# A change to a kernel

A Trainium2 kernel in Tile. Each change is traced through the code before it is run; then its result is given, and at the end why.

## The inputs

From the reference program:

~~~python
kernel_name = 'mk_conv_preact_d4_conv_nchw64_d9e0af'
~~~

The reference program's inputs, by name, type and shape:

~~~text
x: float32 [16, 64, 128, 128]
L0_conv_conv_w: float32 [64, 64]
L2_conv_W: float32 [64, 64, 3, 3]
L2_conv_b: float32 [64]
L3_conv_w_bin: float32 [64, 64, 3, 3]
L3_conv_w1x1: float32 [64, 64, 1, 1]
L3_conv_b1x1: float32 [64]
L3_conv_gamma: float32 [64]
L3_conv_beta: float32 [64]
~~~

## The kernel

This version passes the check below. Parts that the changes do not touch are left out, as marked.

~~~python
from collections import deque
from contextlib import ExitStack
import numpy as np
import concourse.bass as bass
import concourse.tile as tile
from concourse import mybir
from concourse._compat import with_exitstack
F32 = mybir.dt.float32
AF = mybir.ActivationFunctionType
ALU = mybir.AluOpType
AX = mybir.AxisListType
B, C, H, W = 16, 64, 128, 128
P = 128
HW = H * W
HH = H // 2
NP = H // 2
R = 8
NS = HH // R
EARLY = 3
CP = 4
GN_EPS = 1e-5
BN_EPS = 1e-5
TO_SLOTS = [(0, 0, 1, 0), (0, 1, 0, 0), (0, 1, 1, 1), (1, 0, 0, 1), (1, 0, 1, 2), (1, 1, 0, 2)]
TO_PAIRS = [(0, 0, 0, 1), (0, 0, 1, 0), (0, 1, 0, 0), (1, 0, 1, 2), (1, 1, 0, 2), (1, 1, 1, 1)]
PLANE = NP * W
def single(table, n):
    for o in range(2):
        planes = [i for m, i, half, _ in table if (m, half) == (n, o)]
        if len(planes) == 1:
            return o, planes[0]
NAMES = [("I", P), ("same", P), ("all", P), ("gavg", P), ("gmean", P), ("bnavg", P), ("Id", C), ("q", 1),
         ("keep0", 1), ("keep1", 1), ("left", 1), ("right", 1), ("I3", 3 * P), ("lower", 1), ("upper", 1), ("half", 2)]
AT = {}
K_END = 0
# ... lines 35 to 38 left out
    def __init__(self, tc, engine):
        self.tc, self.engine = tc, engine
    def __getattr__(self, name):
        call = getattr(self.engine, name)
        def ordered(*args, **kwargs):
            return self.tc.keep_in_program_order(call(*args, **kwargs))
        return ordered
# ... lines 46 to 49 left out
    def put(name, a):
        k[:, AT[name][0]:AT[name][1]] = a
    same = ch[:, None] == ch[None, :]
# ... lines 53 to 72 left out
def tile_kernel(ctx: ExitStack, tc: tile.TileContext, x, cw_h, w2_t, b2, wbin_t, w1_t, b1, gamma, beta, consts, out):
    nc = tc.nc
    pe, dve, act, sp, pool = (InOrder(tc, e) for e in (nc.tensor, nc.vector, nc.scalar, nc.sync, nc.gpsimd))
    PSUM = bass.MemoryType.PSUM
    cpool = ctx.enter_context(tc.tile_pool(name="cpool", bufs=1))
    dram = ctx.enter_context(tc.tile_pool(name="dram", bufs=1, space=bass.MemoryType.DRAM))
    small = ctx.enter_context(tc.tile_pool(name="small", bufs=4))
    kc = cpool.tile([P, K_END], F32, name="kc")
    def k(name):
        return kc[:, AT[name][0]:AT[name][1]]
    def const(shape, name):
        return cpool.tile(shape, F32, name=name)
    cwh = const([P, C], "cwh")
    b2_sb, b1_sb, gamma_sb, beta_sb = (const([P, 1], n) for n in ("b2_sb", "b1_sb", "gamma_sb", "beta_sb"))
    bn_sum = cpool.tile([P, B * NS], F32, name="bn_sum")
    bn_sq = cpool.tile([P, B * NS], F32, name="bn_sq")
    x2_d = [dram.tile([W + (2 * C + 1) * PLANE], F32, name=f"x2_d{b}") for b in range(B)]
    x3_d = [dram.tile([C * HW], F32, name=f"x3_d{b}") for b in range(B)]
    y_d = [dram.tile([C * HW], F32, name=f"y_d{b}") for b in range(B)]
    def flat(ap):
        return ap.rearrange("p j w -> p (j w)")
    def halves(d, h, r0, n):
        v = d[0:C * HW].rearrange("(c r) -> c r", r=HW)
        return v[:, (h * HH + r0) * W:(h * HH + r0 + n) * W]
    def pairs(d, s):
        return d.rearrange("(c j s w) -> c j s w", j=NP, s=2, w=W)[:, :, s, :]
    def planes(d, shift=0):
        return d[W + shift:W + shift + 2 * C * PLANE].rearrange("(p j w) -> p j w", j=NP, w=W)
    wpool = ctx.enter_context(tc.tile_pool(name="wpool", bufs=1))
    xin = ctx.enter_context(tc.tile_pool(name="xin", bufs=2))
    work = ctx.enter_context(tc.tile_pool(name="work", bufs=2))
    ring = ctx.enter_context(tc.tile_pool(name="ring", bufs=2))
    stp = ctx.enter_context(tc.tile_pool(name="stp", bufs=2))
    ps_two = ctx.enter_context(tc.tile_pool(name="ps_two", bufs=2, space=PSUM))
    ps_one = ctx.enter_context(tc.tile_pool(name="ps_one", bufs=1, space=PSUM))
    ps_po = ctx.enter_context(tc.tile_pool(name="ps_po", bufs=1, space=PSUM))
    ps_g = ctx.enter_context(tc.tile_pool(name="ps_g", bufs=1, space=PSUM))
    ps_sm = ctx.enter_context(tc.tile_pool(name="ps_sm", bufs=1, space=PSUM))
    def sv(name, n=1):
        return small.tile([P, n], F32, tag=name, name=name)
    def cols(o):
        return slice(o * C, (o + 1) * C)
    last = [1]
    def small_product(dst, wt, src):
        for o in (1 - last[0], last[0]):
            pe.matmul(dst[cols(o)], wt[:, cols(o)], src, start=True, stop=True)
        last[0] = o
    bank = ps_sm.tile([P, 512], F32, name="bank")
    turn = [0]
    def sm(n, rows=P):
        if n > 8:
            return bank[0:rows, P:P + n]
        turn[0] = (turn[0] + 1) % 16
        return bank[0:rows, 8 * turn[0]:8 * turn[0] + n]
    xw = wpool.tile([P, W // 2, C + 1, 2], F32, name="xw")
    pool.memset(xw[:, :, C, :], 1.0)
    wb = ring.tile([P, (R + 1) * W + 2], F32, tag="v2", name="wb", bufs=3)
    wb = wb[0:C, 0:9 * C].rearrange("p (y x c) -> p y x c", y=3, x=3)
    w1 = ring.tile([P, R + 2, W], F32, tag="v3", name="w1")[0:C, 0, 0:C]
    sp.dma_start(kc[:, 0:P], consts[:, 0:P])
    pool.dma_start(kc[:, P:K_END], consts[:, P:K_END])
    for t, src in ((wb, wbin_t), (w1, w1_t), (cwh, cw_h)):
        pool.dma_start(t, src)
    junk = wpool.tile([P, R * W], mybir.dt.bfloat16, name="junk")
    wbd = wpool.tile([P, P], F32, name="wbd")
    pool.memset(wbd, 0.0)
    w2 = wpool.tile([P, 3, 3, P], F32, name="w2")
    w3 = wpool.tile([P, 3, 3, P], F32, name="w3")
    pool.memset(w3, 0.0)
    xh = wpool.tile([P, 3, R + 2, W + 2], F32, name="xh")
    pool.memset(xh, 0.0)
    pool.memset(w2, 0.0)
    for t, src in ((b2_sb, b2), (b1_sb, b1), (gamma_sb, gamma), (beta_sb, beta)):
        pool.dma_start(t, src)
    for slot, i, o, ky in TO_SLOTS:
        pool.dma_start(w2[i * C:(i + 1) * C, slot, :, o * C:(o + 1) * C], w2_t[:, ky])
    w0 = wpool.tile([P, P], F32, name="w0")
    pool.memset(w0, 0.0)
    diffs, twins = {}, {}
    for name in ("d2", "d3"):
        diffs[name] = wpool.tile([P, 2, CP, W + 2], F32, name=name)
        pool.memset(diffs[name], 0.0)
        twins[name] = wpool.tile([P, 2, CP, W + 2], F32, name=f"q{name}")
        pool.memset(twins[name], 0.0)
    def weights_of_layer_3(ky):
        pw = bank[C:P, 512 - 3 * C:512].rearrange("p (k c) -> p k c", k=3)
        for kx in range(3):
            pe.matmul(pw[:, kx, :], wb[:, ky, kx, :], w1, start=True, stop=True)
        for slot, i, o, kk in TO_PAIRS:
            if kk == ky:
                act.copy(w3[i * C:(i + 1) * C, slot, :, o * C:(o + 1) * C], pw)
    wm = wpool.tile([P, 3, P], F32, name="wm")
    packed = {}
    def other_weights():
        for n in range(2):
            o = 1 - single(TO_SLOTS, n)[0]
            pool.tensor_copy(wm[:, :, cols(o)], w2[:, n, :, cols(o)])
        for name, w, table in (("pk2", w2, TO_SLOTS), ("pk3", w3, TO_PAIRS)):
            dve.tensor_add(w[:, 2], w[:, 0], w[:, 1])
            packed[name] = wpool.tile([P, 2, C], F32, name=name)
            for n in range(2):
                o, i = single(table, n)
                for kx, half in ((1, i), (0, 1 - i)):
                    pool.tensor_copy(
                        packed[name][half * C:(half + 1) * C, n], w[i * C:(i + 1) * C, n, kx, o * C:(o + 1) * C]
                    )
    now = [0]
    chains = []
    turn_of = [0]
    VECTOR, TENSOR = 1, 0
    def when(who):
        while turn_of[0] % 2 != who:
            yield
    def tick():
        turn_of[0] += 1
        for c in list(chains):
            if next(c, chains) is chains:
                chains.remove(c)
    def rstd(mE, r, me, eps=0.0, root=None):
        dve.tensor_copy(me, mE)
        nv, va = sv("nv"), sv("va")
        dve.scalar_tensor_tensor(nv, me[:, 0:1], me[:, 0:1], me[:, 1:2], op0=ALU.mult, op1=ALU.subtract)
        pool.tensor_scalar(va, nv, -1.0, eps, op0=ALU.mult, op1=ALU.add)
        pool.tensor_tensor(r, va, k("half")[:, 0:1], op=ALU.pow)
        if root is not None:
            pool.tensor_tensor(root, va, k("half")[:, 1:2], op=ALU.pow)
        yield
    def coefficients(st, put, back=None):
        s2 = sv("s2", 2)
        dve.tensor_reduce(s2, st, axis=AX.X, op=ALU.add)
# ... lines 203 to 218 left out
    def gram_chain(b, pg):
        gs = stp.tile([P, C + 1], F32, tag="gs", name=f"gs_{b}", bufs=2)
# ... lines 221 to 234 left out
        g = stp.tile([P, C + 1], F32, tag="g", name=f"g_{b}", bufs=1)
# ... lines 236 to 239 left out
        junk0 = stp.tile([P, C], F32, tag="junk0", name=f"junk0_{b}", bufs=1)
# ... lines 241 to 255 left out
        dd = stp.tile([P, 2, C], F32, tag="dd", name=f"dd_{b}", bufs=1)
# ... lines 257 to 264 left out
        t0 = stp.tile([P, C], F32, tag="t0", name=f"t0_{b}", bufs=1)
        dve.scalar_tensor_tensor(t0, pr[:, 0:C], vv[:, 0:1], g[:, 0:C], op0=ALU.mult, op1=ALU.subtract)
        cs = stp.tile([P, 2, C], F32, tag="cs", name=f"cs_{b}", bufs=1)
        for s in range(2):
            dve.scalar_tensor_tensor(cs[:, s, :], pr[:, C:2 * C], vv[:, 1:2], t0, op0=ALU.mult, op1=ALU.subtract)
        rc = stp.tile([P, C], F32, tag="rc", name=f"rc_{b}", bufs=1)
# ... lines 271 to 283 left out
        ad = stp.tile([P, C], F32, tag="ad", name=f"ad_{b}", bufs=1)
        dve.scalar_tensor_tensor(ad, pq, r2, k("Id"), op0=ALU.mult, op1=ALU.add)
        abd = stp.tile([P, P], F32, tag="abd", name=f"abd_{b}", bufs=EARLY + 3)
        dve.tensor_add(abd, wbd, k("I"))
# ... lines 288 to 295 left out
        pp = stp.tile([P, 2, C], F32, tag="pp", name=f"pp_{b}", bufs=1)
# ... lines 297 to 304 left out
        pk = sm(1)
# ... lines 306 to 322 left out
        co = stp.tile([P, 5], F32, tag="co1", name=f"co1_{b}", bufs=EARLY + 3)
# ... lines 324 to 326 left out
        lead[b] = abd, co
    def gram_product(pg, w, first, end):
        s = w % 2
        pe.matmul(
            pg[s * C:(s + 1) * C, :], xw[:, w // 2, 0:C, s], xw[:, w // 2, :, s],
            start=(w < first + 2), stop=(w >= end - 2),
        )
        last[0] = s
    def rows_to_columns(b, m, t):
        act.copy(
            xw[:, :, m * C // 8:(m + 1) * C // 8, :].rearrange("p w c t -> p c w t"),
            t.rearrange("p c (w t) -> p c w t", t=2),
        )
    rows = []
    def first_gram():
        pg = ps_g.tile([P, CP, W], F32, tag="g", name="pg_0")[:, 0, 0:C + 1]
        src = []
# ... lines 344 to 346 left out
        for m in range(NS):
            t = ring.tile([P, 2, CP, W], F32, tag="x3", name=f"x_first_{m}", bufs=NS + 2)
# ... lines 349 to 352 left out
        for m in range(NS + 1):
            if m < NS:
                two = ps_two.tile([P, 2, CP, W], F32, tag="two", name=f"turned_{m}").rearrange("p a j w -> p (a j) w")
# ... lines 356 to 364 left out
        for m in range(NS):
            t = ring.tile([P, C // 8, W], F32, tag="x3", name=f"xr_1_{m}", bufs=NS + 2)
            sp.dma_start(t, x[1].rearrange("c h w -> h c w")[:, m * C // 8:(m + 1) * C // 8, :])
            rows.append(t)
        for link, _ in enumerate(gram_chain(0, pg)):
            if link in (2, 3, 4, 5, 6):
                rows_to_columns(1, link - 2, rows[link - 2])
    class Gram:
        first, last = 2, NS + 2
        def __init__(self, b):
            self.b, self.xr, self.w, self.parts = b, {}, 0, 0
        def at(self, i, q):
            b = self.b
            n = 4 * (i - NS) + q
            self.part({1: 44, 5: 42, 9: 42}.get(n, 0))
            if n == 10:
                chains.append(gram_chain(b, self.pg))
            if i == 2 and q == 0:
                for m in range(3):
                    self.load(m)
            m = {11: 0, 13: 1, 15: 2, 19: 3, 21: 4, 23: 5, 27: 6, 31: 7}.get(4 * i + q)
            if m is not None:
                rows_to_columns(b, m, self.xr.pop(m))
                if m + 3 < NS:
                    self.load(m + 3)
        def part(self, n):
# ... lines 391 to 393 left out
            if self.b <= 2 * EARLY:
                if self.w == 0:
                    self.pg = ps_g.tile([P, CP, W], F32, tag="g", name=f"pg_{self.b}")[:, 0, 0:C + 1]
# ... lines 397 to 404 left out
        def load(self, m):
            t = xin.tile([P, C // 8, W], F32, tag="xr", name=f"xr_{self.b}_{m}", bufs=3)
            sp.dma_start(t, x[self.b].rearrange("c h w -> h c w")[:, m * C // 8:(m + 1) * C // 8, :])
            self.xr[m] = t
# ... lines 409 to 424 left out
    class Front:
        first, last = -3, NS
        def __init__(self, b):
            self.b, self.xs, self.po, self.x2 = b, {}, {}, {}
            self.four = b >= EARLY
            self.st = stp.tile([P, 2, NS], F32, tag="st2", name=f"st2_{b}")
        def chunk(self, i):
            return xh[:, (self.b * NS + i) % 3]
        def normalized(self, dst, src, rows=slice(0, P)):
            act.activation(dst, src, AF.Identity, bias=self.co[rows, 1:2], scale=self.co[rows, 0:1])
        def load(self, i):
            b = self.b
            t = xin.tile([P, R, W], F32, tag="x", name=f"x_{b}_{i}")
            for h in range(2):
                sp.dma_start(flat(t[h * C:(h + 1) * C]), halves(x[b].rearrange("c h w -> (c h w)"), h, i * R, R))
            self.xs[i] = t
        def mix_four(self, i, g):
            pool, tag = ((ps_po, "po"), (ps_g, "g"))[g]
            po = pool.tile([P, CP, W], F32, tag=tag, name=f"po_{self.b}_{i}_{g}")
            t = self.xs[i][:, g * CP:(g + 1) * CP, :]
            for h in range(2):
                beside.append((po[cols(h)], self.abd[cols(h), cols(h)], t[cols(h)], True, True))
            self.po[i, g] = po
        def mix(self, i, g):
            if self.b == 0 and (i, g) in ((0, 1), (1, 0)):
                po = ps_two.tile([P, 2, CP, W], F32, tag="two", name=f"po_0_{i}_{g}")[:, 0]
            else:
                po = ps_po.tile([P, CP, W], F32, tag="po", name=f"po_{self.b}_{i}_{g}")
            small_product(po, self.abd, self.xs[i][:, g * CP:(g + 1) * CP, :])
            self.po[i, g] = po
        def prepare(self, i, g):
            po = self.po[i, g]
            self.normalized(self.chunk(i)[:, 1 + g * CP:1 + (g + 1) * CP, 1:1 + W], po)
            if g == 0 and i > 0:
                self.normalized(self.chunk(i - 1)[:, R + 1, 1:1 + W], po[:, 0, :])
            if g == 1 and i + 1 < NS:
                self.normalized(self.chunk(i + 1)[:, 0, 1:1 + W], po[:, CP - 1, :])
        def at(self, i, q):
            b = self.b
            if q == 0:
                if i == -3:
                    self.xe = xin.tile([P, W], F32, tag="xe", name=f"xe_{b}", bufs=1)
                    sp.dma_start(self.xe[lo], x[b][:, HH, :])
                    sp.dma_start(self.xe[hi], x[b][:, HH - 1, :])
                    sp.dma_start(x2_d[b][0:W].rearrange("(p w) -> p w", p=1), w0[0:1, 0:W])
                if i + 3 < NS and i + 3 not in self.xs:
                    self.load(i + 3)
                if -1 <= i < NS - 1:
                    self.prepare(i + 1, 1)
                if 1 <= i:
                    self.store(i - 1)
                    act.activation(
                        junk.rearrange("p (j w) -> p j w", w=W), self.x2.pop(i - 1), AF.Square,
                        accum_out=self.st[:, 1, i - 1:i],
                    )
                if i == NS:
                    chains.append(coefficients(self.st, lambda co: coefs2.update({b: co}), b2_sb))
            if q == 1 and -2 <= i < NS - 2:
                if i == -2:
                    self.abd, self.co = lead.pop(b)
                if i == -2 and not self.four:
                    self.pe = ps_g.tile([P, CP, W], F32, tag="g", name=f"pe_{b}")[:, 0, :]
                    small_product(self.pe, self.abd, self.xe)
                if self.four:
                    for g in range(2):
                        self.mix_four(i + 2, g)
                    self.xs.pop(i + 2)
                else:
                    self.mix(i + 2, 0)
            if q == 3 and i == -2 and self.four:
                self.pe = ps_po.tile([P, CP, W], F32, tag="po", name=f"pe_{b}")[:, 0, :]
                small_product(self.pe, self.abd, self.xe)
            if (i, q) == ((-1, 0) if self.four else (-2, 2)):
                nc.gpsimd.memset(self.chunk(0)[lo, 0, :], 0.0)
                self.normalized(self.chunk(0)[hi, 0, 1:1 + W], self.pe[hi], hi)
                self.pel = small.tile([P, W], F32, tag="pel", name=f"pel_{b}", bufs=1)
                self.normalized(self.pel[lo], self.pe[lo], lo)
            if q == 2:
                if i == NS - 2:
                    nc.gpsimd.memset(self.chunk(NS - 1)[hi, R + 1, :], 0.0)
                    act.copy(self.chunk(NS - 1)[lo, R + 1, 1:1 + W], self.pel[lo])
            if 0 <= i < NS:
                self.sobel(i, q)
            if q == 2 and -2 <= i < NS - 2:
                self.prepare(i + 2, 0)
            if q == 3 and -2 <= i < NS - 2 and not self.four:
                self.mix(i + 2, 1)
                self.xs.pop(i + 2)
        def sobel(self, i, q):
            b = self.b
            v = self.chunk(i)
            if q == "first of 0":
                self.u = work.tile([P, R + 1, W + 2], F32, tag="u", name=f"u_{b}_{i}")
                self.e = work.tile([P, R, W + 2], F32, tag="e", name=f"e_{b}_{i}", bufs=1)
# ... lines 519 to 541 left out
        def store(self, i):
            d = planes(x2_d[self.b]).rearrange("(c s) j w -> c s j w", s=2)
            for h in range(2):
                for s in range(2):
                    j0 = (h * HH + i * R) // 2
                    sp.dma_start(
                        d[:, s, j0:j0 + R // 2, :],
                        self.x2[i][h * C:(h + 1) * C].rearrange("p (j s) w -> p s j w", s=2)[:, s],
                    )
    def by_parity(t):
        if isinstance(t, tuple):
            return t
        v = t[:, 0:R, :].rearrange("p (j s) w -> p s j w", s=2)
        return v[:, 0], v[:, 1], t[:, 1:R + 1, :].rearrange("p (j s) w -> p s j w", s=2)[:, 1]
    def difference(name, n, t, m=CP):
        even, odd, after = by_parity(t)
        dve.tensor_sub(diffs[name][:, n, 0:m, 1:1 + W], (after if n else even)[:, 0:m], odd[:, 0:m])
    def taps(o, p, wts, srcs, pad=0):
        made = []
        for kx in (1, 0, 2):
            o0, o1 = (0, W) if kx == 1 else (1, W) if kx == 0 else (0, W - 1)
            for wt, src in zip(wts, srcs):
                made.append((
                    p[cols(o), :, o0:o1], wt[:, kx, cols(o)], src[:, :, o0 + kx - 1 + pad:o1 + kx - 1 + pad]
                ))
        return made
    held = [deque(), deque()]
    def emit(o):
        dst, wt, src, start, stop = held[o].popleft()
        pe.matmul(dst, wt, src, start=start, stop=stop)
        last[0] = o
    sparse, beside = [], []
    def mixing():
        i = now[0] - starts[2][1] - NS * EARLY
        return -2 <= i < NS * (B - EARLY) - 2
    def issue_beside():
        for n in range(0, len(beside), 2):
            for dst, wt, src, start, stop in sparse[n:n + 2] + beside[n:n + 2]:
                pe.matmul(dst, wt, src, start=start, stop=stop)
        for dst, wt, src, start, stop in sparse[len(beside):]:
            pe.matmul(dst, wt, src, start=start, stop=stop)
        last[0] = 1
        sparse.clear()
        beside.clear()
    def issue(halves, before=None, after=None):
        for o in range(2):
            for n, (dst, wt, src) in enumerate(halves[o]):
                held[o].append((dst, wt, src, n == 0 and before != o, n + 1 == len(halves[o]) and after != o))
        while held[0] and held[1]:
            o = 1 - last[0]
            emit(o)
            emit(1 - o)
    def issue_rest():
        while held[0] or held[1]:
            emit(1 - last[0] if held[1 - last[0]] else last[0])
    def products(p, wts, srcs):
        issue([taps(o, p, wts, srcs) for o in range(2)])
    def shared(p, wt, t, m=CP):
        products(p[:, 0:m], [wt], [by_parity(t)[1][:, 0:m]])
    def own(p, n, table, wt, name, m=CP, both=None, apart=None):
        d, q, pk = diffs[name][:, n, 0:m], twins[name][:, n, 0:m], packed[f"pk{name[1]}"][:, n]
        o, _ = single(table, n)
        some = [None, None]
        some[1 - o] = taps(1 - o, p[:, 0:m], [wt[:, n] if both is None else both], [d], 1)
        some[o] = [(p[cols(o), 0:m], pk, q[:, :, 1:1 + W])]
        if not mixing():
            some[o].append((p[cols(o), 0:m, 0:W - 1], wt[:, n, 2, cols(o)], d[:, :, 2:1 + W]))
            issue(some)
        else:
            issue(some, *((o, None) if apart == "before" else (None, o)))
    def last_taps(two, table, wt, name, m=CP, first=False):
        if mixing():
            for n in range(2):
                o, i = single(table, n)
                sparse.append((
                    two[cols(o), n, 0:m], wt[cols(i), n, 2, cols(o)], diffs[name][cols(i), n, 0:m, 2:2 + W],
                    first, not first,
                ))
    tiles3 = {}
    class Layer2:
        first, last = -2, NS
        def __init__(self, b):
            self.b, self.v, self.whole, self.edges, self.p = b, {}, {}, {}, {}
            self.st = stp.tile([P, 2, NS], F32, tag="st3", name=f"st3_{b}")
            tiles3[b] = []
        def load(self, i):
            b = self.b
            N = (R + 1) * W + 2
            t = ring.tile([P, N], F32, tag="v2", name=f"v2_{b}_{i}", bufs=3)
            for c0, c1, shift in ((0, C // 4, 1), (C // 4, C // 2, -1), (C // 2, C, 0)):
                cut = R * W + 1 - shift
                parts = [(0, i * R, N)] if i + 1 < NS else [(0, i * R, cut), (cut, -R, N)]
                for at, j, end in parts:
                    for s in range(2):
                        first = j * W + at - 1 + shift
                        src = x2_d[b][W + first:W + first + 2 * C * PLANE].rearrange("(c s n) -> s c n", s=2, n=PLANE)
                        sp.dma_start(t[s * C + c0:s * C + c1, at:end], src[s, c0:c1, 0:end - at])
            self.v[i] = t[:, 1:N - 1].rearrange("p (j w) -> p j w", w=W)
            self.whole[i] = t
        def store(self, i):
# ... lines 642 to 653 left out
            if i + 1 == NS:
                sp.dma_start(pairs(d, 0)[:, 0:1, :], t[lo, 1, CP - 1:CP])
        def twin(self, n):
            d, q = diffs["d2"], twins["d2"]
            _, i = single(TO_SLOTS, n)
            pool.dma_start(flat(q[cols(i), n]), flat(d[cols(i), n]))
            pool.dma_start(
                flat(q[cols(1 - i), n])[:, 1:CP * (W + 2)], flat(d[cols(i), n])[:, 0:CP * (W + 2) - 1]
            )
        def done(self, co):
            edge = {}
            for half in ("lower", "upper"):
                edge[half] = sv(f"edge_{half}", 2)
                dve.tensor_scalar_mul(edge[half], co, k(half))
            coefs3[self.b] = co, edge
        def square(self, i):
            act.activation(
                junk, tiles3[self.b][i].rearrange("p s j w -> p (s j w)"), AF.Square,
                accum_out=self.st[:, 1, i:i + 1],
            )
        def at(self, i, q):
# ... lines 675 to 677 left out
            if q == 0:
                if i == NS:
                    chains.append(coefficients(self.st, self.done))
                if 1 <= i:
# ... lines 682 to 685 left out
                    x3 = ring.tile([P, 2, CP, W], F32, tag="x3", name=f"x3_{b}_{i - 1}", bufs=NS + 2)
# ... lines 687 to 692 left out
                if 0 <= i < NS:
                    difference("d2", 0, self.v[i], m)
                    self.twin(0)
            if q == 1:
                if i == 0:
                    self.wi = stp.tile([P, 2, 3, P], F32, tag="wi", name=f"wi_{b}", bufs=1)
# ... lines 699 to 703 left out
                if -1 <= i < NS - 1:
# ... lines 705 to 708 left out
                    e = stp.tile([P, 2, R], F32, tag="edges", name=f"edges_{b}_{i + 1}", bufs=3)
# ... lines 710 to 720 left out
                if 0 <= i < NS:
                    self.two = ps_two.tile([P, 2, CP, W], F32, tag="two", name=f"two2_{b}_{i}")
                    last_taps(self.two, TO_SLOTS, w2, "d2", m, True)
            if q == 2:
                if 0 <= i < NS:
                    t = self.v[i]
                    one = ps_one.tile([P, CP, W], F32, tag="one", name=f"one2_{b}_{i}")
                    two = self.two
                    self.p[i] = two, one
                    shared(one, self.wi[:, 0], t, m)
                    if closing:
                        small_product(one[:, m, :], w0, t[:, R, :])
                    both = self.wi[:, 1]
                    own(two[:, 1], 1, TO_SLOTS, w2, "d2", m, both, "before")
                    if closing:
                        p = two[:, 1, m:CP]
                        issue([taps(0, p, [both], [t[:, R:R + 1, :]]), taps(1, p, [both], [t[:, R - 1:R, :]])])
                    self.c = ring.tile([P, CP * W], F32, tag="c2", name=f"c2_{b}_{i}", bufs=1)
                    act.activation(self.c, flat(one), AF.Identity, bias=self.co[:, 5:6])
                if 1 <= i < NS:
                    self.square(i - 1)
                if 1 <= i:
                    self.store(i - 1)
            if q == 3:
                if 0 <= i < NS:
                    t = self.v.pop(i)
                    two, one = self.p[i]
                    both = self.wi[:, 1]
                    own(two[:, 0], 0, TO_SLOTS, w2, "d2", m, both, "before")
                    if closing:
                        p, srcs = two[:, 0, m:CP], [t[:, R - 2:R - 1, :], t[:, R - 1:R, :]]
                        issue([taps(0, p, [w2[:, 0], both], srcs), taps(1, p, [both, w2[:, 1]], srcs)])
            if q == "last of 0" and i == NS:
                self.square(i - 1)
            if q == "last of 3" and -1 <= i < NS - 1:
                difference("d2", 1, self.v[i + 1], CP if i + 2 < NS else CP - 1)
                self.twin(1)
    class Layer3:
        first, last = -1, NS
        def __init__(self, b):
            self.b, self.v, self.p, self.y = b, {}, {}, {}
        def prepare(self, i):
            b, tiles = self.b, tiles3[self.b]
            t = ring.tile([P, R + 2, W], F32, tag="v3", name=f"v3_{b}_{i}")
            self.v[i] = t[:, CP:2 * CP], t[:, 0:CP], t[:, CP + 1:R + 1]
            def norm(dst, src, co):
                act.activation(dst, src, AF.Identity, bias=co[:, 1:2], scale=co[:, 0:1])
            if i == 0:
# ... lines 769 to 779 left out
        def twin(self, n):
            d, q = diffs["d3"], twins["d3"]
            _, i = single(TO_PAIRS, n)
            act.copy(q[cols(i), n, :, 1:1 + W], d[cols(i), n, :, 1:1 + W])
            act.copy(q[cols(1 - i), n, :, 2:2 + W], d[cols(i), n, :, 1:1 + W])
        def at(self, i, q):
            b = self.b
            n = b * NS + i
            if q == 0 and 0 <= i < NS:
                self.twin(1)
                t = self.v[i]
                one = ps_one.tile([P, CP, W], F32, tag="one", name=f"one3_{b}_{i}")
                two = ps_two.tile([P, 2, CP, W], F32, tag="two", name=f"two3_{b}_{i}")
                self.p[i] = two, one
                shared(one, w3[:, 2], t)
                own(two[:, 0], 0, TO_PAIRS, w3, "d3")
            if q == 1:
                if 0 <= i < NS:
                    two, one = self.p[i]
                    own(two[:, 1], 1, TO_PAIRS, w3, "d3")
                    last_taps(two, TO_PAIRS, w3, "d3")
                    self.v.pop(i)
                    self.c = ring.tile([P, CP * W], F32, tag="c3", name=f"c3_{b}_{i}", bufs=1)
                    act.activation(self.c, flat(one), AF.Identity, bias=b1_sb)
                if i + 1 < NS:
                    self.prepare(i + 1)
                if 1 <= i:
                    y = self.y.pop(i - 1)
                    for s in range(2):
                        for z in range(2):
                            v = pairs(y_d[b], s)[:, (i - 1) * R:i * R, :].rearrange("c (n z) w -> c z n w", z=2)
                            sp.dma_start(v[:, z], y[s * C:(s + 1) * C, z])
            if q == 2:
                if 0 <= i < NS:
                    y = ring.tile([P, 2, CP, W], F32, tag="y", name=f"y_{b}_{i}")
                    self.y[i] = y
                    two = self.p.pop(i)[0].rearrange("p s j w -> p s (j w)")
                    dve.scalar_tensor_tensor(
                        y.rearrange("p s j w -> p s (j w)"), two, 1.0,
                        self.c.unsqueeze(1).to_broadcast([P, 2, CP * W]),
                        op0=ALU.mult, op1=ALU.add, accum_out=bn_sum[:, n:n + 1],
                    )
                if i + 1 < NS:
                    difference("d3", 0, self.v[i + 1])
            if q == 3:
                if i + 1 < NS:
                    self.twin(0)
                    difference("d3", 1, self.v[i + 1])
                if 0 <= i < NS:
                    act.activation(
                        junk, self.y[i].rearrange("p s j w -> p (s j w)"), AF.Square,
                        accum_out=bn_sq[:, n:n + 1],
                    )
    starts = ((Layer3, 35), (Layer2, 25), (Front, 15))
    live = {}
    def run(stage, b, i, q):
        if 0 <= b < B and stage.first <= i <= stage.last:
            if (stage, b) not in live:
                live[stage, b] = stage(b)
            live[stage, b].at(i, q)
    first_gram()
    pace = {}
    at = 12
# ... lines 843 to 847 left out
    N = R * W
    parts = [(b, q) for b in range(B) for q in range(C * HW // P // N)]
    room, loaded = deque(), deque()
    def whole(d, q):
        return d.rearrange("(p n) -> p n", p=P)[:, q * N:(q + 1) * N]
    def rest(pool, tag, shape, bufs, n=None):
        for m in range(bufs if n is None else n):
            t = pool.tile([P] + shape, F32, tag=tag, name=f"end_{tag}_{len(room)}", bufs=bufs)
            while len(t.shape) > 2:
                t = t.rearrange("p a b c -> p (a b) c" if len(t.shape) == 4 else "p a b -> p (a b)")
            room.append(t[:, 0:N])
    def slices(t, n):
        room.extend(t[:, j * N:(j + 1) * N] for j in range(n))
    fetched = [0]
    def fetch():
        n = fetched[0]
        if n < len(parts):
            b, q = parts[n]
            yt, rt = room.popleft(), room.popleft()
            sp.dma_start(yt, whole(y_d[b], q))
            sp.dma_start(rt, whole(x3_d[b], q))
            loaded.append((yt, rt))
            fetched[0] += 1
    for step in range(starts[2][1] - 2, steps):
        now[0] = step
        for q in range(4):
# ... lines 874 to 877 left out
            for stage, at in starts:
                if stage is Front and q in (1, 3):
                    issue_rest()
                for b in range(B):
                    run(stage, b, step - at - NS * b, q)
            issue_beside()
            if q in (0, 3):
# ... lines 885 to 900 left out
            if step == last_one - NS and q == 0:
# ... lines 902 to 907 left out
            if step == last_one and q == 0:
                rest(ring, "v2", [(R + 1) * W + 2], 3)
                for t in (diffs["d2"], twins["d2"]):
                    slices(t.rearrange("p n j w -> p (n j w)"), 1)
            if step >= last_one and q == 2:
                n = 3 if step == last_one else 1 if step < last_one + NS - 2 else 0
                rest(ring, "x3", [2, CP, W], NS + 2, n)
# ... lines 915 to 923 left out
    mv = cpool.tile([P, 2], F32, name="mv")
# ... lines 925 to 928 left out
    me = cpool.tile([P, 2], F32, name="me_bn")
    dve.tensor_copy(me, pm)
    var = cpool.tile([P, 1], F32, name="var_bn")
    dve.scalar_tensor_tensor(var, me[:, 0:1], me[:, 0:1], me[:, 1:2], op0=ALU.mult, op1=ALU.subtract)
    dve.tensor_scalar(var, var, -1.0, BN_EPS, op0=ALU.mult, op1=ALU.add)
    sd = cpool.tile([P, 1], F32, name="sd_bn")
    act.activation(sd, var, AF.Sqrt)
    r0 = cpool.tile([P, 1], F32, name="r0_bn")
    dve.reciprocal(r0, sd)
    e = cpool.tile([P, 1], F32, name="e_bn")
    dve.scalar_tensor_tensor(e, var, r0, r0, op0=ALU.mult, op1=ALU.mult)
    dve.tensor_scalar(e, e, -0.5, 1.5, op0=ALU.mult, op1=ALU.add)
    sc = cpool.tile([P, 1], F32, name="sc")
    dve.tensor_mul(sc, r0, e)
    dve.tensor_mul(sc, sc, gamma_sb)
    sh = cpool.tile([P, 1], F32, name="sh")
# ... lines 945 to 954 left out
def kernel(x, L0_conv_conv_w, L2_conv_W, L2_conv_b, L3_conv_w_bin, L3_conv_w1x1, L3_conv_b1x1, L3_conv_gamma,
# ... lines 956 to 958 left out
    def laid(a):
        return np.ascontiguousarray(a)
    def both(a):
        return laid(np.tile(np.asarray(a).reshape(C, -1), (2, 1)))
    def twice(a):
        return laid(np.repeat(np.asarray(a).reshape(C, -1), 2, axis=0))
# ... lines 965 to 977 left out
    args = {
        n: nc.dram_tensor(f"in_{n}", a.shape, mybir.dt.from_np(a.dtype), kind="ExternalInput").ap()
        for n, a in given.items()
    }
    out = nc.dram_tensor("out_0", (B, C, H, W), F32, kind="ExternalOutput").ap()
# ... lines 983 to 987 left out
~~~

## The check

Each version is built for the chip and then run in the instruction-level simulator with its race detector on. The run must end, and the outputs must be finite and agree with the reference within bounds. A version can fail by a data race, a semaphore race, a deadlock, NaN or inf, wrong values, a read of memory that it has not written, or a refusal by the build. The simulator fills memory that was never written with NaN and refuses most reads of bytes that still belong to an earlier tile. Tile gives a tile its slot at its first write; tiles of one tag take their slots in the order in which the code first writes them, while other ready work may be reordered; a deadlock over slots is found when the kernel is built.

## Change 1, to the kernel above

~~~diff
--- before.py
+++ after.py
@@ -148,12 +148,16 @@
         pool.dma_start(w2[i * C:(i + 1) * C, slot, :, o * C:(o + 1) * C], w2_t[:, ky])
     w0 = wpool.tile([P, P], F32, name="w0")
     pool.memset(w0, 0.0)
-    diffs, twins = {}, {}
-    for name in ("d2", "d3"):
-        diffs[name] = wpool.tile([P, 2, CP, W + 2], F32, name=name)
-        pool.memset(diffs[name], 0.0)
-        twins[name] = wpool.tile([P, 2, CP, W + 2], F32, name=f"q{name}")
-        pool.memset(twins[name], 0.0)
+    d2, q2, d3 = [], None, None
+    for name in ("d2a", "d2b", "q2", "d3"):
+        t = wpool.tile([P, 2, CP, W + 2], F32, name=name)
+        pool.memset(t, 0.0)
+        if name in ("d2a", "d2b"):
+            d2.append(t)
+        elif name == "q2":
+            q2 = t
+        else:
+            d3 = t
     def weights_of_layer_3(ky):
         pw = bank[C:P, 512 - 3 * C:512].rearrange("p (k c) -> p k c", k=3)
         for kx in range(3):
@@ -163,6 +167,7 @@
                 act.copy(w3[i * C:(i + 1) * C, slot, :, o * C:(o + 1) * C], pw)
     wm = wpool.tile([P, 3, P], F32, name="wm")
     packed = {}
+    cross = wpool.tile([P, 2, C], F32, name="cross")
     def other_weights():
         for n in range(2):
             o = 1 - single(TO_SLOTS, n)[0]
@@ -176,6 +181,10 @@
                     pool.tensor_copy(
                         packed[name][half * C:(half + 1) * C, n], w[i * C:(i + 1) * C, n, kx, o * C:(o + 1) * C]
                     )
+        for n in range(2):
+            o, i = single(TO_SLOTS, n)
+            for kx in (1, 2):
+                pool.tensor_copy(cross[cols(1 - i), kx - 1], w2[cols(i), n, kx, cols(o)])
     now = [0]
     chains = []
     turn_of = [0]
@@ -435,16 +444,23 @@
         def load(self, i):
             b = self.b
             t = xin.tile([P, R, W], F32, tag="x", name=f"x_{b}_{i}")
-            for h in range(2):
-                sp.dma_start(flat(t[h * C:(h + 1) * C]), halves(x[b].rearrange("c h w -> (c h w)"), h, i * R, R))
+            if self.four:
+                t = t.rearrange("p (h r) w -> p h r w", h=2)
+                v = x[b].rearrange("c (h r) w -> c h (r w)", h=2)
+                for g in range(2):
+                    j = (i * R + g * CP) * W
+                    sp.dma_start(t[cols(g)].rearrange("p h r w -> p h (r w)"), v[:, :, j:j + CP * W])
+            else:
+                for h in range(2):
+                    sp.dma_start(flat(t[h * C:(h + 1) * C]), halves(x[b].rearrange("c h w -> (c h w)"), h, i * R, R))
             self.xs[i] = t
-        def mix_four(self, i, g):
-            pool, tag = ((ps_po, "po"), (ps_g, "g"))[g]
-            po = pool.tile([P, CP, W], F32, tag=tag, name=f"po_{self.b}_{i}_{g}")
-            t = self.xs[i][:, g * CP:(g + 1) * CP, :]
-            for h in range(2):
-                beside.append((po[cols(h)], self.abd[cols(h), cols(h)], t[cols(h)], True, True))
-            self.po[i, g] = po
+        def mix_four(self, i):
+            for g, (pool, tag) in enumerate(((ps_po, "po"), (ps_g, "g"))):
+                self.po[i, g] = pool.tile([P, CP, W], F32, tag=tag, name=f"po_{self.b}_{i}_{g}")
+            t = self.xs.pop(i)
+            for g in range(2):
+                for h in range(2):
+                    mixed.append((self.po[i, g][cols(h)], self.abd[cols(g), cols(g)], t[cols(g), h], True, True))
         def mix(self, i, g):
             if self.b == 0 and (i, g) in ((0, 1), (1, 0)):
                 po = ps_two.tile([P, 2, CP, W], F32, tag="two", name=f"po_0_{i}_{g}")[:, 0]
@@ -486,9 +502,7 @@
                     self.pe = ps_g.tile([P, CP, W], F32, tag="g", name=f"pe_{b}")[:, 0, :]
                     small_product(self.pe, self.abd, self.xe)
                 if self.four:
-                    for g in range(2):
-                        self.mix_four(i + 2, g)
-                    self.xs.pop(i + 2)
+                    self.mix_four(i + 2)
                 else:
                     self.mix(i + 2, 0)
             if q == 3 and i == -2 and self.four:
@@ -553,9 +567,11 @@
             return t
         v = t[:, 0:R, :].rearrange("p (j s) w -> p s j w", s=2)
         return v[:, 0], v[:, 1], t[:, 1:R + 1, :].rearrange("p (j s) w -> p s j w", s=2)[:, 1]
-    def difference(name, n, t, m=CP):
-        even, odd, after = by_parity(t)
-        dve.tensor_sub(diffs[name][:, n, 0:m, 1:1 + W], (after if n else even)[:, 0:m], odd[:, 0:m])
+    def spread(rows, step):
+        ap = list(rows.ap)
+        return bass.AP(tensor=rows.tensor, offset=rows.offset, ap=[ap[0], [step, 2]] + ap[1:])
+    def difference(d, even, odd, m=CP):
+        dve.tensor_sub(d[:, :, 0:m, 1:1 + W], even[:, :, 0:m], odd.unsqueeze(1).to_broadcast([P, 2, CP, W])[:, :, 0:m])
     def taps(o, p, wts, srcs, pad=0):
         made = []
         for kx in (1, 0, 2):
@@ -570,23 +586,24 @@
         dst, wt, src, start, stop = held[o].popleft()
         pe.matmul(dst, wt, src, start=start, stop=stop)
         last[0] = o
-    sparse, beside = [], []
-    def mixing():
-        i = now[0] - starts[2][1] - NS * EARLY
-        return -2 <= i < NS * (B - EARLY) - 2
-    def issue_beside():
-        for n in range(0, len(beside), 2):
-            for dst, wt, src, start, stop in sparse[n:n + 2] + beside[n:n + 2]:
-                pe.matmul(dst, wt, src, start=start, stop=stop)
-        for dst, wt, src, start, stop in sparse[len(beside):]:
+    def both_layers(step):
+        return starts[0][1] <= step < starts[1][1] + NS * B
+    straight, across, mixed = [], [], []
+    def section():
+        while straight or across:
+            for side in (straight, across):
+                for dst, wt, src, start, stop in side[0:2]:
+                    pe.matmul(dst, wt, src, start=start, stop=stop)
+                    last[0] = 1
+                del side[0:2]
+        for dst, wt, src, start, stop in mixed:
             pe.matmul(dst, wt, src, start=start, stop=stop)
-        last[0] = 1
-        sparse.clear()
-        beside.clear()
-    def issue(halves, before=None, after=None):
+            last[0] = 1
+        mixed.clear()
+    def issue(halves):
         for o in range(2):
             for n, (dst, wt, src) in enumerate(halves[o]):
-                held[o].append((dst, wt, src, n == 0 and before != o, n + 1 == len(halves[o]) and after != o))
+                held[o].append((dst, wt, src, n == 0, n + 1 == len(halves[o])))
         while held[0] and held[1]:
             o = 1 - last[0]
             emit(o)
@@ -598,24 +615,32 @@
         issue([taps(o, p, wts, srcs) for o in range(2)])
     def shared(p, wt, t, m=CP):
         products(p[:, 0:m], [wt], [by_parity(t)[1][:, 0:m]])
-    def own(p, n, table, wt, name, m=CP, both=None, apart=None):
-        d, q, pk = diffs[name][:, n, 0:m], twins[name][:, n, 0:m], packed[f"pk{name[1]}"][:, n]
+    def own(p, n, table, wt, d, pk, q=None, m=CP, both=None):
+        d = d[:, n, 0:m]
         o, _ = single(table, n)
-        some = [None, None]
+        some = [[], []]
         some[1 - o] = taps(1 - o, p[:, 0:m], [wt[:, n] if both is None else both], [d], 1)
-        some[o] = [(p[cols(o), 0:m], pk, q[:, :, 1:1 + W])]
-        if not mixing():
-            some[o].append((p[cols(o), 0:m, 0:W - 1], wt[:, n, 2, cols(o)], d[:, :, 2:1 + W]))
-            issue(some)
-        else:
-            issue(some, *((o, None) if apart == "before" else (None, o)))
-    def last_taps(two, table, wt, name, m=CP, first=False):
-        if mixing():
+        if q is not None:
+            some[o] = [
+                (p[cols(o), 0:m], pk[:, n], q[:, n, 0:m, 1:1 + W]),
+                (p[cols(o), 0:m, 0:W - 1], wt[:, n, 2, cols(o)], d[:, :, 2:1 + W]),
+            ]
+        issue(some)
+    def apart(two, table, wt, d):
+        for kx in range(3):
             for n in range(2):
                 o, i = single(table, n)
-                sparse.append((
-                    two[cols(o), n, 0:m], wt[cols(i), n, 2, cols(o)], diffs[name][cols(i), n, 0:m, 2:2 + W],
-                    first, not first,
+                straight.append((
+                    two[cols(o), n], wt[cols(i), n, kx, cols(o)], d[cols(i), n, :, kx:kx + W], kx == 0, kx == 2,
+                ))
+    def apart_across(two, table, q, m):
+        for kx in range(3):
+            for n in range(2):
+                o, i = single(table, n)
+                w = W - 1 if kx == 2 else W
+                wt = cross[cols(1 - i), kx - 1] if kx else packed["pk2"][cols(1 - i), n]
+                across.append((
+                    two[cols(o), n, 0:m, 0:w], wt, q[cols(1 - i), n, 0:m, kx + 1:kx + 1 + w], kx == 0, kx == 2,
                 ))
     tiles3 = {}
     class Layer2:
@@ -653,13 +678,17 @@
                 sp.dma_start(v, t[lo, s, 0:m])
             if i + 1 == NS:
                 sp.dma_start(pairs(d, 0)[:, 0:1, :], t[lo, 1, CP - 1:CP])
-        def twin(self, n):
-            d, q = diffs["d2"], twins["d2"]
-            _, i = single(TO_SLOTS, n)
-            pool.dma_start(flat(q[cols(i), n]), flat(d[cols(i), n]))
-            pool.dma_start(
-                flat(q[cols(1 - i), n])[:, 1:CP * (W + 2)], flat(d[cols(i), n])[:, 0:CP * (W + 2) - 1]
-            )
+        def different(self, i):
+            d, t = d2[i % 2], self.v[i]
+            even, odd, _ = by_parity(t)
+            difference(d, spread(even, 2 * W), odd, CP if i + 1 < NS else CP - 1)
+            for n in range(2):
+                _, k = single(TO_SLOTS, n)
+                if not both_layers(now[0] + 1):
+                    pool.dma_start(flat(q2[cols(k), n]), flat(d[cols(k), n]))
+                pool.dma_start(
+                    flat(q2[cols(1 - k), n])[:, 1:CP * (W + 2)], flat(d[cols(k), n])[:, 0:CP * (W + 2) - 1]
+                )
         def done(self, co):
             edge = {}
             for half in ("lower", "upper"):
@@ -690,9 +719,6 @@
                         self.c.unsqueeze(1).to_broadcast([P, 2, CP * W]),
                         op0=ALU.mult, op1=ALU.add, accum_out=self.st[:, 0, i - 1:i],
                     )
-                if 0 <= i < NS:
-                    difference("d2", 0, self.v[i], m)
-                    self.twin(0)
             if q == 1:
                 if i == 0:
                     self.wi = stp.tile([P, 2, 3, P], F32, tag="wi", name=f"wi_{b}", bufs=1)
@@ -720,7 +746,8 @@
                     self.load(i + 2)
                 if 0 <= i < NS:
                     self.two = ps_two.tile([P, 2, CP, W], F32, tag="two", name=f"two2_{b}_{i}")
-                    last_taps(self.two, TO_SLOTS, w2, "d2", m, True)
+                    if both_layers(now[0]):
+                        apart_across(self.two, TO_SLOTS, q2, m)
             if q == 2:
                 if 0 <= i < NS:
                     t = self.v[i]
@@ -730,11 +757,6 @@
                     shared(one, self.wi[:, 0], t, m)
                     if closing:
                         small_product(one[:, m, :], w0, t[:, R, :])
-                    both = self.wi[:, 1]
-                    own(two[:, 1], 1, TO_SLOTS, w2, "d2", m, both, "before")
-                    if closing:
-                        p = two[:, 1, m:CP]
-                        issue([taps(0, p, [both], [t[:, R:R + 1, :]]), taps(1, p, [both], [t[:, R - 1:R, :]])])
                     self.c = ring.tile([P, CP * W], F32, tag="c2", name=f"c2_{b}_{i}", bufs=1)
                     act.activation(self.c, flat(one), AF.Identity, bias=self.co[:, 5:6])
                 if 1 <= i < NS:
@@ -746,15 +768,20 @@
                     t = self.v.pop(i)
                     two, one = self.p[i]
                     both = self.wi[:, 1]
-                    own(two[:, 0], 0, TO_SLOTS, w2, "d2", m, both, "before")
+                    for n in range(2):
+                        own(
+                            two[:, n], n, TO_SLOTS, w2, d2[i % 2], packed["pk2"],
+                            None if both_layers(now[0]) else q2, m, both,
+                        )
                     if closing:
+                        p = two[:, 1, m:CP]
+                        issue([taps(0, p, [both], [t[:, R:R + 1, :]]), taps(1, p, [both], [t[:, R - 1:R, :]])])
                         p, srcs = two[:, 0, m:CP], [t[:, R - 2:R - 1, :], t[:, R - 1:R, :]]
                         issue([taps(0, p, [w2[:, 0], both], srcs), taps(1, p, [both, w2[:, 1]], srcs)])
             if q == "last of 0" and i == NS:
                 self.square(i - 1)
             if q == "last of 3" and -1 <= i < NS - 1:
-                difference("d2", 1, self.v[i + 1], CP if i + 2 < NS else CP - 1)
-                self.twin(1)
+                self.different(i + 1)
     class Layer3:
         first, last = -1, NS
         def __init__(self, b):
@@ -777,27 +804,31 @@
                 norm(t[:, 0:CP, :], tiles[i][:, 0], self.co)
                 norm(t[:, CP + 1:R, :], tiles[i][:, 1, 0:CP - 1], self.co)
                 norm(t[:, R, :], tiles[i][:, 1, CP - 1, :], self.edge["upper"])
-        def twin(self, n):
-            d, q = diffs["d3"], twins["d3"]
-            _, i = single(TO_PAIRS, n)
-            act.copy(q[cols(i), n, :, 1:1 + W], d[cols(i), n, :, 1:1 + W])
-            act.copy(q[cols(1 - i), n, :, 2:2 + W], d[cols(i), n, :, 1:1 + W])
+        def twin(self):
+            for n in range(2):
+                _, i = single(TO_PAIRS, n)
+                act.copy(d2[0][cols(i), n, :, 1:1 + W], d3[cols(i), n, :, 1:1 + W])
+                act.copy(d2[0][cols(1 - i), n, :, 2:2 + W], d3[cols(i), n, :, 1:1 + W])
         def at(self, i, q):
             b = self.b
             n = b * NS + i
             if q == 0 and 0 <= i < NS:
-                self.twin(1)
                 t = self.v[i]
                 one = ps_one.tile([P, CP, W], F32, tag="one", name=f"one3_{b}_{i}")
                 two = ps_two.tile([P, 2, CP, W], F32, tag="two", name=f"two3_{b}_{i}")
                 self.p[i] = two, one
                 shared(one, w3[:, 2], t)
-                own(two[:, 0], 0, TO_PAIRS, w3, "d3")
+                if not both_layers(now[0]):
+                    own(two[:, 0], 0, TO_PAIRS, w3, d3, packed["pk3"], d2[0])
             if q == 1:
                 if 0 <= i < NS:
                     two, one = self.p[i]
-                    own(two[:, 1], 1, TO_PAIRS, w3, "d3")
-                    last_taps(two, TO_PAIRS, w3, "d3")
+                    if both_layers(now[0]):
+                        for k in range(2):
+                            own(two[:, k], k, TO_PAIRS, w3, d3, None)
+                        apart(two, TO_PAIRS, w3, d3)
+                    else:
+                        own(two[:, 1], 1, TO_PAIRS, w3, d3, packed["pk3"], d2[0])
                     self.v.pop(i)
                     self.c = ring.tile([P, CP * W], F32, tag="c3", name=f"c3_{b}_{i}", bufs=1)
                     act.activation(self.c, flat(one), AF.Identity, bias=b1_sb)
@@ -820,11 +851,11 @@
                         op0=ALU.mult, op1=ALU.add, accum_out=bn_sum[:, n:n + 1],
                     )
                 if i + 1 < NS:
-                    difference("d3", 0, self.v[i + 1])
+                    even, odd, _ = self.v[i + 1]
+                    difference(d3, spread(even, W), odd)
             if q == 3:
-                if i + 1 < NS:
-                    self.twin(0)
-                    difference("d3", 1, self.v[i + 1])
+                if i + 1 < NS and not both_layers(now[0] + 1):
+                    self.twin()
                 if 0 <= i < NS:
                     act.activation(
                         junk, self.y[i].rearrange("p s j w -> p (s j w)"), AF.Square,
@@ -880,7 +911,7 @@
                     issue_rest()
                 for b in range(B):
                     run(stage, b, step - at - NS * b, q)
-            issue_beside()
+            section()
             if q in (0, 3):
                 for b in range(B):
                     run(Layer2, b, step - starts[1][1] - NS * b, f"last of {q}")
@@ -898,6 +929,8 @@
             if q == 1 and step == first + 5:
                 other_weights()
             tick()
+            if step == starts[1][1] + NS * B - 1 and q == 0:
+                pool.memset(d2[0], 0.0)
             if step == last_one - NS and q == 0:
                 slices(xw.rearrange("p w c t -> p (w c t)"), 8)
                 slices(xh.rearrange("p a j w -> p (a j w)"), 3)
@@ -907,7 +940,7 @@
                 rest(work, "e", [R, W + 2], 1)
             if step == last_one and q == 0:
                 rest(ring, "v2", [(R + 1) * W + 2], 3)
-                for t in (diffs["d2"], twins["d2"]):
+                for t in (d2[1], q2):
                     slices(t.rearrange("p n j w -> p (n j w)"), 1)
             if step >= last_one and q == 2:
                 n = 3 if step == last_one else 1 if step < last_one + NS - 2 else 0
~~~

### Trace

1. Hunks in order.
- `diffs`/`twins` (four tiles) become `d2[0]`, `d2[1]`, `q2`, `d3`, same shape [128,2,4,130], all zeroed.
- New `cross` [128,2,64], filled in `other_weights` from `w2`.
- `Front.load` for `four`: partitions are (g,c), free is (h,4,W). `mix_four` queues four matmuls in `mixed`.
- `spread` builds an AP by hand; `difference` does both n in one `tensor_sub`.
- `section`, `both_layers`, `apart`, `apart_across` replace `sparse`/`beside`; `issue` always sets start on the first tap.
- Layer2: `different` at "last of 3", both `own` at q 3. Layer3: `twin` writes `d2[0]`.
- `memset(d2[0])` at step 152; the tail reuses `d2[1]`, `q2`.

Partly left out: `prepare`, `store`, `constants`, `gram_chain` and the lines that set `m` and `closing`.

2. Space. Four difference tiles before and after; `cross` adds 2·64·4 = 512 B a partition. The total cannot be formed. PSUM tags are unchanged.

3. Tables. `single(TO_SLOTS,0)`: half 0 has planes [1], giving (o,i)=(0,1). n=1: half 0 has [0,1], half 1 has [0], giving (1,0). `TO_PAIRS` n=0: half 0 has [0,1], half 1 has [0], giving (1,0); n=1: half 0 has [0], then `(1,0,1,2)` is i=0,o=1 and `(1,1,0,2)` is i=1,o=0, so half 0 has [1] alone, giving (0,1). Correction: for n=1, half 0 is [1], not [0].

4. `cross`. n=0 writes partitions 0:64 from `w2[64:128,0,kx,0:64]`; n=1 writes 64:128 from `w2[0:64,1,kx,64:128]`. All of it is written. Is a partition-moving Pool copy new? The `packed` copy with `(0, 1 - i)` moves halves likewise, and the lines left between do not write `w2[:,0:2]`. `other_weights` precedes the first `own` that needs `packed`; the first read of `cross` is at step 35.

5. Schedule. `both_layers` holds for steps 35..152 (25+128=153). Layer2 runs chunks at steps 25..152, Layer3 at 35..162. Layer2 uses the packed path at 25..34, Layer3 at 153..162. `different` at step s copies the straight half of `q2` when `not both_layers(s+1)`: s=24..33 feed steps 25..34. At s=152, i=7 fails `i < NS - 1`, so Layer2 does not touch `q2` or `d2` there.

6. `spread`, Layer2. `self.v[i]` has 9 rows of W. `even` is rows 0,2,4,6; step 2W gives rows 2,4,6,8, which is the old `after` (`t[1:9]`, s=1). Largest element: 1+9·128−1=1152 of N=1154. Dim 0 is kept; 256 is smaller than the row of 1154, so the rule of the Trainium skill, "SBUF — State Buffer", that later dims step inside the partition is respected. Layer3: the tuple is rows 4:8, 0:4, 5:9; `spread(even, W)` gives 4:8 and 5:9. Both match. The `m` of n=0 was the `m` of chunk i, and it is now 4, or 3 for the last chunk, as in the old n=1 call.

7. Lifetimes of `d2`. `different(i+1)` at the end of step i writes `d2[(i+1)%2]`; `own` at q 3 of step i reads `d2[i%2]`. Some held matmuls may be emitted late: can one cross an overwrite? `issue_rest()` runs before Front at q 3, after Layer2, and before "last of 3". Across images: step i=7 reads `d2[1]` while image b+1 at i=−1 writes `d2[0]`. `q2` is read in `section()` at q 1, or in `own` at q 3, both before the rewrite.

8. `apart_across` indices. `q2[cols(1-i),n]` flat position p+1 holds `d` position p, so column c holds data index c−2, with columns 0 and 1 zero. kx=0 reads 1..128: index x−1, weight `pk2[cols(1-i)]`, which is kx 0. kx=1 reads 2..129: index x. kx=2 reads 3..129, 127 wide, into outputs 0..126: index x+1. Column 0 of rows 1 to 3 comes from pad column 129 of `d`, zeroed and not written by `difference`; that of row 0 is not copied. `apart` reads `d3[..., kx:kx+W]`: index x+kx−1 with zero pads. Both agree with `taps`.

9. Written-bits. `two` is two banks, one per n. The Trainium skill, "PSUM — Partial Sum Buffer", says a start clears bits over the bank on the quadrants written only. Layer2: `across` opens and closes half o of bank n at q 1; `own` at q 3 starts half 1−o, disjoint quadrants. The closing `issue` calls start new groups on rows m:4 of both halves. Does that start precede an unfinished group? Per half, `held` is a queue: half 0 holds three taps of n=1 (1−o=0), half 1 three of n=0, then the closing taps. Each group ends before the next starts in its half. In Layer3, `own` k=0 fills `held[0]`, k=1 fills `held[1]`, all six emitted; `apart` finishes in `section()` before the q 2 read.

10. Row tiles in one bank. The Trainium skill, "PSUM — Partial Sum Buffer", warns that different row tiles must not write one bank together. `straight` pair: n=0 rows 0:64, columns 64:128, bank A0; n=1 rows 64:128, columns 0:64, bank A1. `across` pair: n=0 rows 0:64, columns 0:64, bank B0; n=1 rows 64:128, columns 64:128, bank B1. Each bank keeps one row tile through all kx. `mixed`: g=0 uses rows 0:64 into `po` for both h; g=1 rows 64:128 into `g`. The neighbour before the first `straight` matmul is a 128-row tap into the other half of the same banks, so different quadrants and another tiling mode. At q 3 the 128-row taps follow after other full-row work.

11. `mix_four` values. `t[cols(g),h]` holds rows h·64+i·8+g·4..+4 of each channel; `v` last offset (56+4)·128+512=8192, the limit. The output lands in `po[i,g][cols(h)]` as before. It needs both diagonal blocks of `abd` equal; `abd` mixes channels of one image for both halves, but its building is partly unseen.

12. `d2[0]` as Layer3 twin. Last Layer2 read: b=15, i=6, step 151 q 3, flushed. Memset at 152 q 0. `twin` first runs at 152 q 3 (b=14, i=5, `both_layers(153)` false), after `difference(d3)` at q 2. It writes columns 1..128 and 2..129; column 1 of the shifted half held Layer2 data and is zeroed by the memset. At step 34 `both_layers(35)` is true, so no twin while Layer2 owns the tile. Reads at q 0 and q 1 flush at q 1 before the next `d3` write at q 2. The tail takes `d2[1]` and `q2` only, both finished by 152.

13. Slots of `two`, bufs 2. Layer3's tile is first written at q 1 and freed at q 2; Layer2's is first written in `section()` at q 1, after its predecessor's read at q 0. At most two are live. At steps 25..34 only Layer2 uses them.

14. Weighing. No fault follows from the printed lines. The riskiest new accesses are the four-tile matmuls in `section()`, closed by each bank keeping one row tile, and the reuse of `d2[0]`, closed by `pool.memset(d2[0], 0.0)`. Remaining risks are the 512 B of SBUF and dependency tracking of the hand-built AP. The forecast is a pass.

Verdict before the run: it passes the check (chance of passing: 66 in 100).

### Result

The version passed the check. It also gave the right result on a Trainium2 chip.

## Why change 1 passed

A near version failed with a data race:

~~~text
PsumBankConflict: PSUM bank conflict (core 0): PE WRITE(two2_1_4_3351) and the earlier PE WRITE(two2_1_4_3351) both use PSUM bank 2, partitions 0-31, and nothing orders them: the earlier instruction is PE instruction #1456 and engine PE is only synchronized with PE instructions through #1435. PSUM collision: two Tensor Engine matmuls from different row tiles (stationary operands at SBUF partitions 0 and 64, tiling mode 64x64) write the same PSUM bank quadrant (partitions 0-63 and 0-63) without ordering. The PE array runs different row tiles of one tiling mode concurrently; on trn2 this is NRT error 1004 (PSUM_COLLISION) at 4 or more fp32 columns per matmul and silently wrong sums at 1-2 colu [cut]
~~~

From that version to this one (the hunks that bear on the fault; 4 others are left out):

~~~diff
--- before.py
+++ after.py
@@ -584,8 +589,5 @@
     def both_layers(step):
         return starts[0][1] <= step < starts[1][1] + NS * B
-    def mixing():
-        i = now[0] - starts[2][1] - NS * EARLY
-        return -2 <= i < NS * (B - EARLY) - 2
-    straight, across = [], []
+    straight, across, mixed = [], [], []
     def section():
         while straight or across:
@@ -621,14 +627,13 @@
             ]
         issue(some)
-    def apart(two, table, wt, d, kxs, first, end, m=CP):
-        for kx in kxs:
+    def apart(two, table, wt, d):
+        for kx in range(3):
             for n in range(2):
                 o, i = single(table, n)
                 straight.append((
-                    two[cols(o), n, 0:m], wt[cols(i), n, kx, cols(o)], d[cols(i), n, 0:m, kx:kx + W],
-                    kx == first, kx == end,
+                    two[cols(o), n], wt[cols(i), n, kx, cols(o)], d[cols(i), n, :, kx:kx + W], kx == 0, kx == 2,
                 ))
-    def apart_across(two, table, q, kxs, first, end, m=CP):
-        for kx in kxs:
+    def apart_across(two, table, q, m):
+        for kx in range(3):
             for n in range(2):
                 o, i = single(table, n)
@@ -636,5 +641,5 @@
                 wt = cross[cols(1 - i), kx - 1] if kx else packed["pk2"][cols(1 - i), n]
                 across.append((
-                    two[cols(o), n, 0:m, 0:w], wt, q[cols(1 - i), n, 0:m, kx + 1:kx + 1 + w], kx == first, kx == end,
+                    two[cols(o), n, 0:m, 0:w], wt, q[cols(1 - i), n, 0:m, kx + 1:kx + 1 + w], kx == 0, kx == 2,
                 ))
     tiles3 = {}
@@ -743,9 +748,5 @@
                     self.two = ps_two.tile([P, 2, CP, W], F32, tag="two", name=f"two2_{b}_{i}")
                     if both_layers(now[0]):
-                        if mixing():
-                            apart_across(self.two, TO_SLOTS, q2, (0, 1), 0, None, m)
-                            apart(self.two, TO_SLOTS, w2, d2[i % 2], (2,), None, 2, m)
-                        else:
-                            apart_across(self.two, TO_SLOTS, q2, (0, 1, 2), 0, 2, m)
+                        apart_across(self.two, TO_SLOTS, q2, m)
             if q == 2:
                 if 0 <= i < NS:
~~~

The exposed place is the run of 64-row matmuls in `section()`. The message and the Trainium skill, "PSUM — Partial Sum Buffer", state the same rule: matmuls from different row tiles of one tiling mode must not write one bank quadrant unordered.

In the near version, under `if mixing():`, Layer2's `self.two` took taps 0 and 1 from `apart_across` (rows `cols(1 - i)`) and tap 2 from `apart` (rows `cols(i)`). Both write `two[cols(o), n]`. For n=0, `single(TO_SLOTS, 0)` is (0, 1): stationary operands at partitions 0 and 64, output on 0-63, as the message reports. `two2_1_4` falls at step 25+8+4 = 37, where 37−15−24 = −2 first makes `mixing()` true. The message names the tile but not the taps; in the printed lines no other 64-row matmuls write `two2` on partitions 0-63, so it is this pair.

Here `apart_across(self.two, TO_SLOTS, q2, m)` issues all three taps from `cols(1 - i)`, so each bank of `two2` keeps one 64-row tile. Layer3's `apart` does the same with `cols(i)`, and `mixed` uses `cols(g)` for both h of one `po` bank. The `own` taps into the `two` banks while `both_layers` holds span 128 rows and write the other half. In the original kernel `last_taps` was safe because it was the only 64-row writer of `two`, always from `cols(i)`.

The trace in hindsight. Step 10 decided it.

Step 5 is false in "Layer2 does not touch `q2` or `d2` there": at step 152, b=15, i=7 reads `q2` at q 1 and `d2[1]` at q 3; only `different` is skipped.

Step 10 is false in "The neighbour before the first `straight` matmul is a 128-row tap" at steps 35 and 36: Front b=2 (i=4, 5) issues `small_product` into `po` in between.

Step 13 is false for steps 153..162 in "Layer3's tile is first written at q 1": with `both_layers` false, `own` writes it at q 0. Still at most two tiles are live.

Step 4 (timing of `other_weights`), step 6 (`m`), step 11 (`abd`) and step 13 (the q 0 read) rested on left-out lines. The result settles the 512 B, the build of the `spread` operand and the `abd` blocks.

To carry over. When a change spreads 64-row matmuls over the array, list for each PSUM bank and quadrant the start partition of every stationary operand that writes it, under each branch of the schedule. Taps of one tiling mode that accumulate into one output should come from one row tile unless something orders them.
